# A change to a kernel

A Trainium2 kernel in raw Bass. Each change is traced through the code before it is run; then its result is given, and at the end why.

## The inputs

From the reference program:

~~~python
kernel_name = 'mk_lm_tower_d1_tok_ids1024_r4_5ae3b3'
~~~

The reference program's inputs, by name, type and shape:

~~~text
x: int32 [2, 2048]
L0_tok_U: float32 [25000, 64]
L0_tok_s: float32 [64]
L0_tok_Vt: float32 [64, 256]
L0_attn_keys: float32 [1, 1024, 256]
L0_attn_values: float32 [1, 1024, 256]
L0_attn_Wq_w: float32 [256, 256]
L0_attn_Wq_b: float32 [256]
L0_attn_Wk_w: float32 [256, 256]
L0_attn_Wk_b: float32 [256]
L0_attn_Wv_w: float32 [256, 256]
L0_attn_Wv_b: float32 [256]
L0_ffn_wg: float32 [256, 8]
L0_ffn_W: float32 [8, 256, 256]
L0_ffn_b: float32 [8, 256]
~~~

## The kernel

This version passes the check below. Parts that the changes do not touch are left out, as marked.

~~~python
# ... lines 1 to 5 stand in the diff
ACT = mybir.ActivationFunctionType
AX = mybir.AxisListType
F32 = mybir.dt.float32
BF16 = mybir.dt.bfloat16
I32 = mybir.dt.int32
P = 128
V, R = 25000, 64
H = 256
KC = H // P
B, S, T = 2, 2048, 1024
NH = 16
DH = H // NH
HG = 4
NG = NH // HG
SB = 512
NSB = S // SB
NBLK = B * NG * NSB
TT = T // P
J = 8
TG = P * J
NTG = B * S // TG
E = 8
CAP = B * S // E
EPS = 1e-5
SCALE = float(DH) ** -0.5
PIECES = (0, 0, 0, 1, 1, 2)
KPIECES = (0, 1, 2, 0, 1, 0)
KR = 16 * len(PIECES)
AHEAD = 13
# ... lines 35 to 40 stand in the diff
    def mark(self, ins):
        ins.then_inc(self.sem, 1)
        self.n += 1
        return self.n
    def link(self, ins):
        self.mark(ins)
        self.eng.wait_ge(self.sem, self.n)
def build(nc, x, U, s_rank, Vt, keys, values, Wq_w, Wq_b, Wk_w, Wk_b, Wv_w, Wv_b, wg, We, be, out):
    with ExitStack() as ctx:
        def sb(name, shape, dt=F32):
            return ctx.enter_context(nc.sbuf_tensor(name, shape, dt))
        def sem(name):
            return ctx.enter_context(nc.semaphore(name))
        q_dram = nc.dram_tensor("q_dram", (3, NBLK, HG * DH, SB), BF16).ap()
        k_dram = nc.dram_tensor("k_dram", (3, H, T), BF16).ap()
        a_dram = nc.dram_tensor("a_dram", (NBLK, P, SB), F32).ap()
        xd_dram = nc.dram_tensor("xd_dram", (E * CAP, PAY), F32).ap()
        rd_dram = nc.dram_tensor("rd_dram", (NBLK, HG, SB), F32).ap()
        res = sb("res", [P, NTG, J * H])
        kst = sb("kst", [P, NH * T], BF16)
        qst = sb("qst", [P, 4, HG, SB], BF16)
        vaug = sb("vaug", [P, NG, TT * HG * 32])
        vblk = sb("vblk", [P, TT, HG, 32])
        probs_area = sb("probs_area", [P, 2 * J * PAY])
        probs = probs_area[:, 0:4 * RING * SB].rearrange("p (r s) -> p r s", s=2 * SB)
        acc = sb("acc", [P, 2, SB])
# ... lines 67 to 74 left out
        idx = sb("idx", [P, NTG * J], I32)
        srank = sb("srank", [R, 1])
        vt = sb("vt", [R, H])
        bq = sb("bq", [P, KC])
        bk = sb("bk", [P, KC])
        bv = sb("bv", [1, H])
        wgs = sb("wgs", [P, KC, E])
        early = sb("early", [P, 7680])
# ... lines 83 to 89 stand in the diff
        ri = sb("ri", [P, J], I32)
        rt = sb("rt", [P, J])
        rstd = sb("rstd", [P, 2, J])
        eidi = sb("eidi", [P, E], I32)
        eid = sb("eid", [P, E])
        rank8 = sb("rank8", [P, E])
        tidi = sb("tidi", [P, J], I32)
        tid = sb("tid", [P, J])
# ... lines 98 to 110 left out
        sidx = sb("sidx", [P, NTG, J], I32)
        pay_area = sb("pay_area", [P, 2 * J * PAY])
        oidx = sb("oidx", [P, 4, HG], I32)
        empty = sb("empty", [P, 4, HG])
        nmr = sb("nmr", [P, 2, J])
        def view(k):
            return probs[:, 2 * k:2 * k + 2, :].rearrange("p a b -> p (a b)")
        y_v = view(0).rearrange("p (j h) -> p j h", j=J)
        yT_v = view(1).rearrange("p (k t) -> p k t", k=KC)
        q32_v = view(2).rearrange("p (k t) -> p k t", k=KC)
        r_v = view(3).rearrange("p (k t) -> p k t", k=KC)
        kst32 = kst[:, :].bitcast(F32)
        flat = probs[:, :, :].rearrange("p a b -> p (a b)")
        pay = [a[:, n * J * PAY:(n + 1) * J * PAY].rearrange("p (j h) -> p j h", j=J)
               for a in (pay_area, probs_area) for n in range(2)]
        x_load = [p[:, 0:HG] for p in pay]
# ... lines 127 to 132 stand in the diff
        rdb = [early[:, 4608:6656], vaug[:, 0:2].rearrange("p a b -> p (a b)")]
        y2T = [a.rearrange("p (k t) -> p k t", k=KC) for a in
               [rdb[0]] + 3 * [vaug[:, 2:4].rearrange("p a b -> p (a b)")]]
        xe_T = [vaug[:, 2 + n].rearrange("p (c t) -> p c t", c=KC) for n in range(2)]
        we_load = kst32[:, 0:4096].rearrange("p (e c h) -> p e c h", e=E, c=KC)
        we_T = kst32[:, 4096:8192].rearrange("p (e n) -> p e n", e=E)
        flat = res[:, :, :].rearrange("p g n -> p (g n)")
        y_out = flat[:, 0:4096].rearrange("p (e n h) -> p e n h", e=4, n=HG)
        y_sum = flat[:, 4096:6144].rearrange("p (e n h) -> p e n h", e=2, n=HG)
        bb = flat[:, 6144:7168].rearrange("p (e h) -> p e h", e=4)
        we_now = flat[:, 7168:8192].rearrange("p (e n) -> p e n", e=2)
        ps = ctx.enter_context(nc.psum_tensor("ps", [P, 8, 512], F32))
        MAX_BANK, PV_BANK = 3, 7
        EXP_BANK = (0, 1, 2, 1)
        EXP_BACK = (4, 2, 4, 2)
        names = """w_loaded c_loaded keys_loaded values_loaded idx_loaded const_made wT_ready wT_kept
            rows_gathered0 rows_gathered1 rows_gathered2 rows_gathered3 uT_ready uT_kept emb_ready
            prelude_rstd y_ready res_made turned turned_kept projected projected_kept q_split pieces_stored
            k_stacked ones_set ones_made n_chain q_pieces_stored
            q_loaded va_loaded vb_loaded scores_ready exp_done pv_done max_ready max_done max_chain
            mpc_ready mrow_ready m_loaded acc_ready acc_stored
            zeroed att_loaded0 att_loaded1 att_loaded2 att_loaded3 t_chain y2_ready tT_ready tT_kept lg_ready
            lg_shifted ex_ready cnt_ready pre_ready sidx_ready scattered x_loaded0 x_loaded1 x_loaded2 x_loaded3
            xT_ready xT_kept e_ready0 e_ready1 y_free0 y_free1 e_chain y_chain y_out_ready we_kept
            out_stored0 out_stored1 out_stored2 out_stored3 base_stored den_loaded we_loaded rden_ready rden_stored
            h2_ready num_scaled weT_ready weT_kept rstd_ready zset p_chain ohs sp_go pool_go pe_go dve_go""".split()
        sm = {n: sem(n) for n in names}
        def stand(eng, name):
            eng.sem_inc(sm[name], 1)
        block = ctx.enter_context(nc.Block())
        @block.sync
        def _(sp):
            sp.dma_start(idx[:, :].rearrange("p (b h j) -> p b h j", b=B, j=J),
# ... lines 166 to 168 left out
                if n == 1:
                    sp.dma_start(keys_in, keys.rearrange("o (n p) h -> p (o n) h", p=P)).then_inc(sm["keys_loaded"], 16)
            sp.dma_start(bq[:, :], Wq_b.rearrange("(c p) -> p c", p=P), allow_slow_non_contiguous=True).then_inc(sm["c_loaded"], 16)
            sp.dma_start(bk[:, :], Wk_b.rearrange("(c p) -> p c", p=P), allow_slow_non_contiguous=True).then_inc(sm["c_loaded"], 16)
            sp.dma_start(bv[:, :], Wv_b.rearrange("(o h) -> o h", o=1)).then_inc(sm["c_loaded"], 16)
            sp.dma_start(srank[:, :], s_rank.rearrange("(r o) -> r o", o=1), allow_slow_non_contiguous=True).then_inc(sm["c_loaded"], 16)
            sp.dma_start(vt[:, :], Vt).then_inc(sm["c_loaded"], 16)
            sp.dma_start(wgs[:, :, :], wg.rearrange("(c p) e -> p c e", p=P)).then_inc(sm["c_loaded"], 16)
# ... lines 177 to 183 stand in the diff
                             k_dram[pc].rearrange("(h i) t -> i h t", i=DH)).then_inc(sm["k_stacked"], 16)
            def store_q(g):
                sp.wait_ge(sm["q_split"], g + 2)
                for r in range(3):
                    for c in range(KC):
# ... lines 189 to 195 stand in the diff
                    sp.dma_start(qst[16 * r:16 * r + 16, ds(i % 4, 1)].rearrange("p o j s -> p (o j) s"),
                                 q_dram[pc, ds(i, 1)].rearrange("o (j i) s -> (o i) j s", i=DH)
                                 ).then_inc(sm["q_loaded"], 16)
            def load_v(i, half):
                n = HALF_V
                sp.dma_start(vblk[:, 4 * half:4 * half + 4].rearrange("p t j c -> p (t j c)"),
                             vaug[:, ds((i // NSB) % NG, 1), half * n:(half + 1) * n].rearrange("p o n -> p (o n)")
                             ).then_inc(sm["vb_loaded" if half else "va_loaded"], 16)
            def load_m(i):
                sp.wait_ge(sm["mrow_ready"], i + 1)
                for c in range(2):
                    row = qst[KR + c:KR + c + 1, ds(i % 4, 1)].rearrange("p o j (t q s) -> p (o j t) q s", q=4, s=32)
                    for q in range(4):
                        sp.dma_start(row[:, :, q, :], mrow[32 * q + 16 * c:32 * q + 16 * c + 16, :]
                                     ).then_inc(sm["m_loaded"], 16)
            HALF_V = 4 * HG * 32
            store_q(0)
            store_q(1)
            sp.wait_ge(sm["q_pieces_stored"], 2 * 12 * 16)
            for i in range(3):
                load_q(i)
                if i < 2:
                    sp.wait_ge(sm["q_loaded"], 96 * (i + 1))
            store_q(2)
            store_q(3)
            sp.wait_ge(sm["ones_set"], 2)
            sp.wait_ge(sm["projected_kept"], 8)
            load_v(0, 0)
            sp.wait_ge(sm["q_pieces_stored"], NTG * 12 * 16)
            load_m(0)
            def store_acc(i):
                sp.wait_ge(sm["acc_ready"], i + 1)
                sp.dma_start(a_dram[ds(i, 1)].rearrange("o p s -> (o p) s"),
                             acc[:, ds(i % 2, 1)].rearrange("p o s -> p (o s)")).then_inc(sm["acc_stored"], 16)
            def block_sp(i, first=False, more_q=True, more=True, mid=None, end=None):
                sp.wait_ge(sm["pv_done"], TT * i)
                load_v(i, 1)
                if not first:
                    store_acc(i - 1)
                if more_q:
                    sp.wait_ge(sm["scores_ready"], HG * TT * i)
                    sp.wait_ge(sm["q_loaded"], 96 * (i + 3))
                    load_q(i + 3)
                if more:
                    load_m(i + 1)
                    if mid:
                        mid()
                    sp.wait_ge(sm["pv_done"], TT * i + 4)
                    load_v(i + 1, 0)
                if end:
                    end()
            block_sp(0, first=True)
# ... lines 248 to 257 stand in the diff
                sp.wait_ge(sm["rden_ready"], b + 1)
                sp.dma_start(rd_dram[n * b:n * (b + 1)].rearrange("n j s -> (n j) s"), rden[64 * b:64 * b + 64]
                             ).then_inc(sm["rden_stored"], 16)
            def load_att(g):
                for q in range(2):
                    for j in range(HG):
                        p0 = 64 * q + DH * j
                        n0 = 8 * g + 4 * q
                        sp.dma_start(num[g % 2][p0:p0 + DH].rearrange("p (n s) -> p n s", n=4),
                                     a_dram[n0:n0 + 4, 32 * j:32 * j + DH].rearrange("n x s -> x n s")
# ... lines 268 to 270 left out
                for q in range(2):
                    for j in range(HG):
                        p0 = 64 * q + DH * j
                        n0 = 8 * g + 4 * q
                        sp.dma_start(rdb[g % 2][p0:p0 + DH].rearrange("p (n s) -> p n s", n=4),
                                     rd_dram[n0:n0 + 4, j].unsqueeze(0).broadcast_to([DH, 4, SB])
                                     ).then_inc(sm[f"att_loaded{g}"], 16)
            def store_base(g):
                sp.wait_ge(sm["h2_ready"], g + 1)
                sp.dma_start(out[g * TG:(g + 1) * TG].rearrange("(p j) h -> p j h", p=P), pay[g][:, :, H:2 * H]
                             ).then_inc(sm["base_stored"], 16)
            def att0():
                store_rden(0)
                load_att(0)
            def att1():
# ... lines 286 to 300 stand in the diff
            sp.wait_ge(sm["lg_ready"], 1)
            load_att(2)
            sp.dma_start(we_load, We.rearrange("e (c p) h -> p e c h", p=P)).then_inc(sm["we_loaded"], 16)
            load_att(3)
            store_base(2)
            store_base(3)
            sp.wait_ge(sm["scattered"], NTG * J * 16)
            def load_expert(e, par):
# ... lines 309 to 311 left out
            sp.wait_ge(sm["base_stored"], NTG * 16)
# ... lines 313 to 318 left out
        def _(pool):
# ... lines 320 to 326 left out
            ch.link(pool.iota(eidi[:, :], [[1, E]], 0, 0))
            ch.link(pool.iota(tidi[:, :], [[1, J]], 1, J))
            ch.link(pool.tensor_copy(identb[:, :], ident[:, :]))
            ch.link(pool.tensor_copy(eid[:, :], eidi[:, :]))
            ch.link(pool.tensor_copy(tid[:, :], tidi[:, :]))
            pool.tensor_scalar(rank8[:, :], eid[:, :], -1.0, float(E), ALU.mult, ALU.add).then_inc(sm["const_made"], 1)
            pool.wait_ge(sm["idx_loaded"], 16)
            for g in range(NTG):
# ... lines 335 to 340 stand in the diff
                pool.dma_start(xd_dram[n * CAP:(n + 1) * CAP, :].rearrange("(p j) h -> p (j h)", p=P), zeros
                               ).then_inc(sm["zeroed"], 16)
            pool.wait_ge(sm["zeroed"], 16 * E)
            for g in range(2):
                pool.wait_ge(sm[f"att_loaded{g}"], 16 * 16)
                pool.tensor_tensor(num[g], num[g], rdb[g], ALU.mult).then_inc(sm["num_scaled"], 1)
                pool.wait_ge(sm["num_scaled"], g + 1)
                pool.tensor_tensor(pay[g][:, :, H:2 * H], res[:, g].rearrange("p (j h) -> p j h", j=J),
                                   num[g].rearrange("p (j h) -> p j h", j=J), ALU.add).then_inc(sm["h2_ready"], 1)
            pool.wait_ge(sm["zeroed"], 16 * E)
            for g in range(NTG):
# ... lines 352 to 356 left out
            pool.wait_ge(sm["base_stored"], 16 * NTG)
            with pool.Fori(0, E // 4) as u:
                for par in range(4):
                    pool.wait_ge(sm["y_out_ready"], 4 * u + par + 1)
                    stand(pool, "pool_go")
                    for n in range(4):
                        pool.indirect_dma_start(
                            out, bass.IndirectOffsetOnAxis(ap=oidx[:, par, n:n + 1], axis=0), y_out[:, par, n], None,
                            bounds_check=B * S - 1, oob_is_err=False).then_inc(sm[f"out_stored{par}"], 16)
# ... lines 366 to 368 left out
        def _(pe):
            pe.wait_ge(sm["w_loaded"], 48)
            pe.wait_ge(sm["const_made"], 1)
            for n, w in enumerate((1, 0, 2)):
                for k in range(KC):
                    for c in range(KC):
                        mm = pe.transpose(ps[:, n, (k * KC + c) * P:(k * KC + c + 1) * P],
                                          wload[:, w, c, k * P:(k + 1) * P], ident[:, :])
                mm.then_inc(sm["wT_ready"], 1)
            def turn_rows(st, src):
                for m in range(4):
                    k, q = m // 2, m % 2
                    if m >= 2:
                        pe.wait_ge(sm["turned_kept"], 4 * st + m - 1)
                    elif st:
                        pe.wait_ge(sm["projected_kept"], 4 * (st - 1) + m + 3)
                    for n in range(4):
                        mm = pe.transpose(ps[:, 6 + m % 2, n * P:(n + 1) * P], src[:, 4 * q + n, k * P:(k + 1) * P], ident[:, :])
                    mm.then_inc(sm["turned"], 1)
            def project(st, w):
                pe.wait_ge(sm["turned_kept"], 4 * st + 4)
                for m in range(4):
                    if m >= 2:
                        pe.wait_ge(sm["projected_kept"], 4 * st + m - 1)
                    if w == 2:
                        for u in range(2):
                            n, o = 2 * m + u, ps[:, 6 + m % 2, u * H:(u + 1) * H]
                            for k in range(KC):
                                pe.matmul(o, yT_v[:, k, n * P:(n + 1) * P], wT[:, 2, k, :], start=(k == 0), stop=False)
                            mm = pe.matmul(o, ones[0:1, :], bv[:, :], start=False, stop=True)
                    else:
                        c, n = m // 2, m % 2
                        for k in range(KC):
                            mm = pe.matmul(ps[:, 6 + m % 2, :], wT[:, w, k, c * P:(c + 1) * P],
                                           yT_v[:, k, n * 512:(n + 1) * 512], start=(k == 0), stop=(k == 1))
                    mm.then_inc(sm["projected"], 1)
            def embed(g):
# ... lines 406 to 408 left out
                for q in range(2):
                    for n in range(4):
                        mm = pe.transpose(ps[0:R, q, n * P:(n + 1) * P], gemb[:, g, 4 * q + n, :], ident[:, :])
# ... lines 412 to 415 left out
                for j in range(J):
                    mm = pe.matmul(ps[:, 2 + j // 2, (j % 2) * H:(j % 2 + 1) * H], uT[:, j * P:(j + 1) * P], vt[:, :],
# ... lines 418 to 428 left out
            embed(0)
            pe.wait_ge(sm["values_loaded"], 16)
            turn_rows(1, values_in)
            pe.wait_ge(sm["ones_made"], 1)
            project(1, 2)
            for g in range(1, NTG):
                embed(g)
                token_group(g - 1)
            token_group(NTG - 1)
            pe.wait_ge(sm["k_stacked"], 6 * 16)
            pe.wait_ge(sm["ones_set"], 2)
            pe.wait_ge(sm["res_made"], NTG)
            pe.wait_ge(sm["projected_kept"], 4 * (NTG + 2))
            pe.wait_ge(sm["const_made"], 1)
            def maximum(m, t, gi, u):
                if t == 0 and u == 0:
                    pe.wait_ge(sm["q_loaded"], 96 * (m + 1))
                hg = (m // NSB) % NG
                j, half, st = 2 * (t % 2) + u // 2, u % 2, t // 2
                if not (isinstance(gi, int) and gi == 0):
                    pe.wait_ge(sm["max_done"], 4 * gi + u - 3)
                pe.matmul(ps[:, MAX_BANK + u, :],
                          qst[0:KR, ds(m % 4, 1), j, st * P:(st + 1) * P].rearrange("p o s -> p (o s)"),
                          kst[0:KR, ds((hg * HG + j) * T + half * 512, 512)],
                          start=True, stop=True).then_inc(sm["max_ready"], 1)
            def score(i, t, j):
                hg = (i // NSB) % NG
                n = HG * TT * i + HG * t + j + 1 - EXP_BACK[j]
                if not (isinstance(n, int) and n < 1):
                    pe.wait_ge(sm["exp_done"], n)
                pe.matmul(ps[:, EXP_BANK[j], :], kst[0:KR + 2, ds((hg * HG + j) * T + t * P, P)],
                          qst[0:KR + 2, ds(i % 4, 1), j, :].rearrange("p o s -> p (o s)"),
                          start=True, stop=True).then_inc(sm["scores_ready"], 1)
            def pv(i, t):
                pe.wait_ge(sm["exp_done"], HG * (TT * i + t + 1))
                if t == 0:
                    pe.wait_ge(sm["va_loaded"], 16 * (i + 1))
                    pe.wait_ge(sm["acc_ready"], i)
                if t == 4:
                    pe.wait_ge(sm["vb_loaded"], 16 * (i + 1))
                for j in range(HG):
                    mm = pe.matmul(ps[32 * j:32 * j + 32, PV_BANK, :], vblk[:, t, j, :],
# ... lines 471 to 473 left out
            def block_pe(i, first=False, ahead=TT, extra={}):
                pe.wait_ge(sm["m_loaded"], 128 * (i + 1))
                for t in range(TT):
# ... lines 477 to 479 left out
                    for step in "s0 m0 s1 s2 m1 pv s3 m2 m3".split():
# ... lines 481 to 493 left out
            with pe.Fori(0, (NBLK - 4) // 2) as u:
                for par in range(2):
                    block_pe(2 * u + par + 1)
            block_pe(NBLK - 3)
            block_pe(NBLK - 2, ahead=2 * TT - AHEAD)
            TURN_BANK = ((3, 4, 5, 6), (0, 1, 2, 4), (3, 5, 6, 7), (0, 1, 2, 4))
            def turn_y2(g):
                pe.wait_ge(sm["y2_ready"], g + 1)
                for k in range(KC):
                    for q in range(2):
                        for n in range(4):
                            mm = pe.transpose(ps[:, TURN_BANK[g][2 * k + q], n * P:(n + 1) * P],
                                              pay[g][:, 4 * q + n, k * P:(k + 1) * P], ident[:, :])
                        mm.then_inc(sm["tT_ready"], 1)
            def logits(g):
                pe.wait_ge(sm["tT_kept"], 4 * g + 4)
                for j in range(J):
                    for k in range(KC):
                        mm = pe.matmul(ps[:, TURN_BANK[g][0], j * E:(j + 1) * E], y2T[g][:, k, j * P:(j + 1) * P], wgs[:, k, :],
                                       start=(k == 0), stop=(k == 1))
                mm.then_inc(sm["lg_ready"], 1)
            def prefix(g):
                pe.wait_ge(sm["cnt_ready"], g + 1)
                bank = TURN_BANK[g][0]
                pe.matmul(ps[:, bank, 64:64 + E], upper[:, :], cnt[:, :], start=True, stop=True)
                pe.matmul(ps[:, bank, 80:80 + E], ones[:, :], cnt[:, :], start=True, stop=True).then_inc(sm["pre_ready"], 1)
            def turn_we(experts):
                for e in experts:
                    if e >= 3:
                        pe.wait_ge(sm["weT_kept"], e - 2)
                    for k in range(KC):
                        for c in range(KC):
                            mm = pe.transpose(ps[:, 5 + e % 3, (k * KC + c) * P:(k * KC + c + 1) * P],
                                              we_load[:, e, c, k * P:(k + 1) * P], ident[:, :])
                    mm.then_inc(sm["weT_ready"], 1)
# ... lines 529 to 531 left out
            block_pe(NBLK - 1, ahead=0, extra={1: last_maxima, 4: lambda: logits(0), 7: lambda: prefix(0)})
            pv(NBLK - 1, TT - 1)
            pe.wait_ge(sm["exp_done"], HG * TT * NBLK)
            turn_y2(1)
            logits(1)
            prefix(1)
            pe.wait_ge(sm["acc_ready"], NBLK)
            pe.wait_ge(sm["sidx_ready"], 1)
            turn_y2(2)
# ... lines 541 to 553 stand in the diff
                for par in range(4):
                    e, half = 4 * u + par, par % 2
                    pe.wait_ge(sm[f"y_free{half}"], 2 * u + par // 2 + 1)
                    pe.wait_ge(sm[f"x_loaded{par}"], 32 * u + 32)
                    for k in range(KC):
                        for n in range(4):
                            mm = pe.transpose(ps[:, 2 * half + k, n * P:(n + 1) * P], x_load[par][:, n, k * P:(k + 1) * P],
                                              ident[:, :])
# ... lines 562 to 564 left out
                    for n in range(4):
                        o = ps[:, 4 + 2 * half + n // 2, (n % 2) * H:(n % 2 + 1) * H]
                        for k in range(KC):
# ... lines 568 to 572 left out
        def _(act):
            act.wait_ge(sm["c_loaded"], 6 * 16)
            def keep_turned(st):
                if st:
                    act.wait_ge(sm["projected"], 4 * st)
                for m in range(4):
                    act.wait_ge(sm["turned"], 4 * st + m + 1)
                    act.activation(yT_dst(st, m), ps_turned(st, m), ACT.Copy).then_inc(sm["turned_kept"], 1)
            def yT_dst(st, m):
                k, q = m // 2, m % 2
                if st < 2:
                    return yT_v[:, k, q * 512:(q + 1) * 512]
                return yT_v[:, k].rearrange("p (t j) -> p j t", j=J)[:, 4 * q:4 * q + 4]
# ... lines 586 to 604 stand in the diff
                    act.wait_ge(sm["projected"], 4 + m + 1)
                    for u in range(2):
                        dst = vaug[:, :, :].rearrange("p g (t j c) -> p g t j c", t=TT, j=HG)[:, :, 2 * m + u, :, 0:DH]
                        ins = act.activation(dst, ps[:, 6 + m % 2, u * H:(u + 1) * H].rearrange("p (g j c) -> p g j c", g=NG, j=HG),
                                             ACT.Relu)
                    ins.then_inc(sm["projected_kept"], 1)
            def keep_u(g):
                if g:
                    act.wait_ge(sm["emb_ready"], g)
                for q in range(2):
                    act.wait_ge(sm["uT_ready"], 2 * g + q + 1)
                    act.activation(uT[:, q * 512:(q + 1) * 512], ps[0:R, q, :], ACT.Identity, scale=srank[:, 0:1]
                                   ).then_inc(sm["uT_kept"], 1)
            def norm_rows(g):
                act.wait_ge(sm["prelude_rstd"], g + 1)
                act.wait_ge(sm["turned"], 4 * (g + 1))
                for j in range(J):
                    ins = act.activation(y_v[:, j, :], ps[:, 2 + j // 2, (j % 2) * H:(j % 2 + 1) * H], ACT.Identity,
                                         bias=nmr[:, g % 2, j:j + 1], scale=rstd[:, g % 2, j:j + 1])
                ins.then_inc(sm["y_ready"], 1)
            keep_turned(0)
            keep_projected(0, bk)
            keep_u(0)
            keep_turned(1)
            keep_v()
            norm_rows(0)
# ... lines 631 to 638 stand in the diff
            def exps(i, t, first=False):
                for j in range(HG):
                    act.wait_ge(sm["scores_ready"], HG * (TT * i + t) + j + 1)
                    if not (isinstance(i, int) and i == 0 and t < RING) and j == 0:
                        act.wait_ge(sm["pv_done"], TT * i + t - RING + 1)
                    act.activation(probs[:, 2 * (t % RING) + j // 2, (j % 2) * SB:(j % 2 + 1) * SB],
                                   ps[:, EXP_BANK[j], :], ACT.Exp, scale=SCALE).then_inc(sm["exp_done"], 1)
                    if j == HG - 2 and t == 0 and not first:
                        keep_acc(i - 1)
            def keep_acc(i):
                act.wait_ge(sm["pv_done"], TT * (i + 1))
                if not (isinstance(i, int) and i < 2):
                    act.wait_ge(sm["acc_stored"], 16 * (i - 1))
                act.activation(acc[:, ds(i % 2, 1)].rearrange("p o s -> p (o s)"), ps[:, PV_BANK, :], ACT.Copy
                               ).then_inc(sm["acc_ready"], 1)
            def shares(g):
                act.wait_ge(sm["lg_shifted"], g + 1)
                act.activation(ex[:, :, :], lg[:, :, :], ACT.Exp).then_inc(sm["ex_ready"], 1)
# ... lines 657 to 663 left out
            with act.Fori(1, NBLK // 2 - 1) as u:
                for par in range(2):
                    block_act(2 * u + par)
            block_act(NBLK - 2)
            block_act(NBLK - 1, extra={6: lambda: shares(0)})
            keep_acc(NBLK - 1)
            def norm_act(g):
                act.wait_ge(sm["rstd_ready"], g + 1)
                for j in range(J):
                    ins = act.activation(pay[g][:, j, 0:H], pay[g][:, j, H:2 * H], ACT.Identity,
                                         bias=nmr[:, g % 2, j:j + 1], scale=rstd[:, g % 2, j:j + 1])
                ins.then_inc(sm["y2_ready"], 1)
            def keep_y2(g):
                act.wait_ge(sm["lg_ready"], g)
                for n in range(4):
                    act.wait_ge(sm["tT_ready"], 4 * g + n + 1)
                    act.activation(y2T[g][:, n // 2, (n % 2) * 512:(n % 2 + 1) * 512], ps[:, ((0, 1, 2, 4), (3, 5, 6, 7))[g == 2][n], :],
                                   ACT.Copy).then_inc(sm["tT_kept"], 1)
            def keep_we(experts):
                for e in experts:
                    act.wait_ge(sm["weT_ready"], e + 1)
                    act.activation(we_T[:, e], ps[:, 5 + e % 3], ACT.Copy).then_inc(sm["weT_kept"], 1)
            keep_y2(1)
            shares(1)
# ... lines 688 to 699 stand in the diff
                    act.wait_ge(sm[f"e_ready{half}"], 2 * (2 * u + par // 2))
                    act.activation(we_now[:, half], we_T[:, ds(e, 1)].rearrange("p o n -> p (o n)"), ACT.Copy
                                   ).then_inc(sm["we_kept"], 1)
                    for k in range(KC):
                        act.wait_ge(sm["xT_ready"], 2 * e + k + 1)
                        act.activation(xe_T[half][:, k], ps[:, 2 * half + k], ACT.Copy).then_inc(sm["xT_kept"], 1)
        @block.vector
        def _(dve):
            dve.memset(ones[:, :], 1.0).then_inc(sm["ones_made"], 1)
            for w in range(3):
                dve.wait_ge(sm["wT_ready"], w + 1)
                dve.tensor_copy(wT[:, (1, 0, 2)[w]].rearrange("p c h -> p (c h)"), ps[:, w, :]).then_inc(sm["wT_kept"], 1)
            dve.memset(vaug[:, :, :], 1.0).then_inc(sm["ones_set"], 1)
            dve.memset(base[:, :], 0.0).then_inc(sm["ones_made"], 1)
            early_chain = Chain(dve, sm["n_chain"])
            def rsqrt_steps(link, rstd):
                link(dve.tensor_scalar(std[:, :], mv[:, :, 1], EPS, None, ALU.add))
                link(dve.tensor_scalar(ri[:, :], std[:, :].bitcast(I32), 1, None, ALU.arith_shift_right))
                link(dve.tensor_scalar(rstd.bitcast(I32), ri[:, :], -1.0, float(0x5f3759df), ALU.mult, ALU.add))
                for _ in range(3):
                    link(dve.tensor_tensor(rt[:, :], rstd, rstd, ALU.mult))
                    link(dve.tensor_tensor(rt[:, :], rt[:, :], std[:, :], ALU.mult))
                    link(dve.tensor_scalar(rt[:, :], rt[:, :], -0.5, 1.5, ALU.mult, ALU.add))
# ... lines 723 to 731 stand in the diff
                    early_chain.mark(dve.bn_stats(stats[:, j, :], ps[:, 2 + j // 2, (j % 2) * H:(j % 2 + 1) * H]))
                dve.wait_ge(sm["n_chain"], early_chain.n)
                for j in range(J):
                    early_chain.mark(dve.bn_aggr(mv[:, j, :], stats[:, j, :]))
                dve.wait_ge(sm["n_chain"], early_chain.n)
                rsqrt_steps(early_chain.link, rstd[:, g % 2])
                dve.scalar_tensor_tensor(out=nmr[:, g % 2], in0=mv[:, :, 0], scalar=-1.0, in1=rstd[:, g % 2],
                                         op0=ALU.mult, op1=ALU.mult).then_inc(sm["prelude_rstd"], 1)
                dve.wait_ge(sm["prelude_rstd"], g + 1)
            def add_rows(g):
                dve.wait_ge(sm["y_ready"], g + 1)
                dve.tensor_tensor(res[:, g], ps[:, 2:6, :].rearrange("p b n -> p (b n)"), y_v.rearrange("p j h -> p (j h)"),
                                  ALU.add).then_inc(sm["res_made"], 1)
# ... lines 745 to 756 stand in the diff
                    dve.wait_ge(sm["max_done"], 4 * TT * (m + 1))
                    dve.tensor_tensor(mxb[:, :], mx[:, ds(m % 2, 1), 0, :].rearrange("p o c -> p (o c)"),
                                      mx[:, ds(m % 2, 1), 1, :].rearrange("p o c -> p (o c)"), ALU.max
                                      ).then_inc(sm["max_chain"], 1)
                elif u == 1:
                    dve.wait_ge(sm["max_chain"], 2 * m + 1)
                    dve.tensor_scalar(mpc[:, 0:16], mxb[:, :], -1.0, None, ALU.mult).then_inc(sm["max_chain"], 1)
                elif u == 2:
                    dve.wait_ge(sm["max_chain"], 2 * m + 2)
                    dve.scalar_tensor_tensor(out=mpc[:, 16:32], in0=mxb[:, :], scalar=-1.0, in1=mpc[:, 0:16],
                                             op0=ALU.mult, op1=ALU.subtract).then_inc(sm["mpc_ready"], 1)
# ... lines 768 to 772 left out
            def block_dve(m, first=False, after=None):
                for t in range(TT):
                    for u in range(4):
                        j, half, st = 2 * (t % 2) + u // 2, u % 2, t // 2
                        dve.wait_ge(sm["max_ready"], 4 * (TT * m + t) + u + 1)
                        col = 4 * j + st
                        dve.tensor_reduce(mx[:, ds(m % 2, 1), half, col:col + 1].rearrange("p o c -> p (o c)"),
                                          ps[:, MAX_BANK + u, :], AX.X, ALU.max).then_inc(sm["max_done"], 1)
# ... lines 781 to 786 left out
            with dve.Fori(1, NBLK // 2 - 1) as u2:
                for par in range(2):
                    block_dve(2 * u2 + par)
            def invert0(t):
                if t == 1:
                    dve.wait_ge(sm["den_loaded"], 16)
                if 1 <= t <= 4:
                    dve.reciprocal(rden[0:64, (t - 1) * P:t * P], rden[0:64, (t - 1) * P:t * P]).then_inc(sm["t_chain"], 1)
# ... lines 795 to 797 left out
            block_dve(NBLK - 2, after=invert0)
            block_dve(NBLK - 1)
            for u in range(4):
                combine(NBLK - 1, u)
            n_chain = [4]
            def mark(ins):
                n_chain[0] += 1
                ins.then_inc(sm["t_chain"], 1)
            def settle():
                dve.wait_ge(sm["t_chain"], n_chain[0])
            def link(ins):
                mark(ins)
                settle()
# ... lines 811 to 826 left out
            def norm_dve(g):
                for j in range(J):
                    mark(dve.tensor_scalar(pay[g][:, j, 0:H], pay[g][:, j, H:2 * H], mv[:, j, 0:1], rstd[:, g % 2, j:j + 1],
                                           ALU.subtract, ALU.mult))
# ... lines 831 to 838 left out
            def keep_y2_dve(g):
                dve.wait_ge(sm["num_scaled"], g + 1)
                for n in range(4):
                    dve.wait_ge(sm["tT_ready"], 4 * g + n + 1)
                    dve.tensor_copy(y2T[g][:, n // 2, (n % 2) * 512:(n % 2 + 1) * 512], ps[:, TURN_BANK[g][n], :]
# ... lines 844 to 846 left out
            def shift_logits(g):
                bank = TURN_BANK[g][0]
                dve.wait_ge(sm["lg_ready"], g + 1)
                lps = ps[:, bank, 0:J * E].rearrange("p (j e) -> p j e", j=J)
                link(dve.tensor_reduce(c1[:, :], lps, AX.X, ALU.max))
                dve.tensor_tensor(lg[:, :, :], lps, bj(c1), ALU.subtract).then_inc(sm["lg_shifted"], 1)
            def route(g):
# ... lines 854 to 867 left out
                link(dve.tensor_tensor(loc[:, 0, :], ps[:, bank, 64:64 + E], base[:, :], ALU.add))
                for j in range(1, J):
                    link(dve.tensor_tensor(loc[:, j, :], loc[:, j - 1, :], oh[:, j - 1, :], ALU.add))
                link(dve.tensor_tensor(base[:, :], ps[:, bank, 80:80 + E], base[:, :], ALU.add))
                link(dve.tensor_tensor(loc[:, :, :], loc[:, :, :], oh[:, :, :], ALU.mult))
                link(dve.tensor_reduce(c2[:, :], loc[:, :, :], AX.X, ALU.add))
                link(dve.tensor_scalar(kept[:, :], c2[:, :], float(CAP), None, ALU.is_lt))
                mark(dve.tensor_tensor(pay[g][:, :, 2 * H], c1[:, :], kept[:, :], ALU.mult))
                mark(dve.tensor_copy(pay[g][:, :, 2 * H + 1], tid[:, :]))
                link(dve.scalar_tensor_tensor(out=slot[:, :], in0=c3[:, :], scalar=float(CAP), in1=c2[:, :],
                                              op0=ALU.mult, op1=ALU.add))
                link(dve.tensor_scalar(c2[:, :], kept[:, :], float(-2 * E * CAP), float(2 * E * CAP), ALU.mult, ALU.add))
                dve.tensor_tensor(sidx[:, g], slot[:, :], c2[:, :], ALU.add).then_inc(sm["sidx_ready"], 1)
                link(dve.tensor_scalar(tid[:, :], tid[:, :], float(TG), None, ALU.add))
            statistics(0)
            norm_dve(0)
            statistics(1)
            keep_y2_dve(0)
# ... lines 886 to 892 stand in the diff
            residual(2)
            statistics(2)
            rstd_for_act(2)
            residual(3)
            statistics(3)
            rstd_for_act(3)
            shift_logits(2)
# ... lines 900 to 902 left out
            dve.wait_ge(sm["scattered"], 16 * NTG * J)
            dve.sem_inc(sm["y_free0"], 1)
            dve.sem_inc(sm["y_free1"], 1)
            with dve.Fori(0, E // 4) as u:
                for par in range(4):
# ... lines 908 to 911 left out
                    dve.tensor_scalar(empty[:, par], tok, 0.0, float(2 * B * S), ALU.is_equal, ALU.mult).then_inc(sm["e_chain"], 1)
# ... lines 913 to 915 left out
                    for n in range(2):
                        dve.wait_ge(sm[f"e_ready{half}"], 2 * (2 * u + par // 2) + n + 1)
                        dve.tensor_tensor(y_sum[:, half, 2 * n:2 * n + 2],
                                          ps[:, 4 + 2 * half + n].rearrange("p (n h) -> p n h", n=2),
# ... lines 920 to 931 left out
def kernel(**inputs):
    import numpy as _np
    import concourse.bacc as _bacc
    from concourse import mybir as _mybir
    from concourse.bass_utils import run_bass_kernel_spmd as _run
# ... lines 937 to 942 left out
    args.append(nc.dram_tensor("out_h", (B * S, H), _mybir.dt.float32, kind="ExternalOutput").ap())
    build(nc, *args)
    r = _run(nc, [arrays], core_ids=[0])
    return r.results[0]["out_h"].reshape(B, S, H)
~~~

## The check

Each version is built for the chip and then run in the instruction-level simulator with its race detector on. The run must end, and the outputs must be finite and agree with the reference within bounds. A version can fail by a data race, a semaphore race, a deadlock, NaN or inf, wrong values, a read of memory that it has not written, or a refusal by the build. The simulator fills memory that was never written with NaN and refuses most reads of bytes that still belong to an earlier tile. The race detector takes semaphore waits and drains, with what follows from them, as order. Queue order serves between TensorE's matmuls and transposes, except in the row-tile case below; on another engine it does not order a compute instruction's write after an earlier compute instruction's read, whatever the distance. It also counts as data races, when nothing orders them, two engines on one PSUM bank and 32-partition quadrant, reads included; two matmuls from different row tiles of one tiling mode into one bank and quadrant; and two Pool instructions in which different Q7 cores both read or both write the same 16 partitions, the cores being counted from each operand's start partition. A wait on an engine's compute instruction covers its earlier compute instructions. Most reads of SBUF or PSUM bytes last written under another tensor's name are refused, padding included.

## Change 1, to the kernel above

~~~diff
--- before.py
+++ after.py
@@ -1,5 +1,6 @@
 from contextlib import ExitStack
 import concourse.bass as bass
+import numpy as np
 from concourse import mybir
 from concourse.bass import ds
 ALU = mybir.AluOpType
@@ -35,6 +36,7 @@
 PAY = 2 * H + 2
 LAST = NBLK * TT
 RING = 4
+ONE_ONE = float(np.array([0x3F803F80], np.uint32).view(np.float32)[0])
 class Chain:
     def __init__(self, eng, sem):
         self.eng, self.sem, self.n = eng, sem, 0
@@ -83,7 +85,6 @@
         wload = early[:, 0:1536].rearrange("p (w c h) -> p w c h", w=3, c=KC)
         wT = early[:, 1536:3072].rearrange("p (w c h) -> p w c h", w=3, c=KC)
         uT = early[0:R, 3072:4096]
-        pieces = early[:, 4608:7680].bitcast(BF16).rearrange("p (r c t) -> p r c t", r=3, c=KC)
         stats = sb("stats", [P, J, 6])
         mv = sb("mv", [P, J, 2])
         std = sb("std", [P, J])
@@ -127,6 +128,10 @@
         zeros = pay_area[:, 0:HG * PAY]
         gemb = pay_area[:, HG * PAY:HG * PAY + NTG * J * R].rearrange("p (g j r) -> p g j r", g=NTG, j=J)
         keys_in = y_v
+        q32 = [q32_v, r_v]
+        pieces = [early[:, 4608:7680], pay_area[:, 2 * HG * PAY:2 * HG * PAY + 3072]]
+        pieces = [a.bitcast(BF16).rearrange("p (r c t) -> p r c t", r=3, c=KC) for a in pieces]
+        SLOT = (0, None, 1, 0, 1, 0)
         values_in = pay_area[:, 2 * HG * PAY:2 * HG * PAY + J * H].rearrange("p (j h) -> p j h", j=J)
         num = [early[:, 0:2048], early[:, 2048:4096]]
         rden = early[:, 4096:4608]
@@ -177,7 +182,7 @@
             sp.dma_start(values_in, values.rearrange("o (n p) h -> p (o n) h", p=P)).then_inc(sm["values_loaded"], 16)
             sp.wait_ge(sm["q_split"], 1)
             for r in range(3):
-                sp.dma_start(k_dram[r].rearrange("(c p) t -> p c t", p=P), pieces[:, r]).then_inc(sm["pieces_stored"], 16)
+                sp.dma_start(k_dram[r].rearrange("(c p) t -> p c t", p=P), pieces[0][:, r]).then_inc(sm["pieces_stored"], 16)
             sp.wait_ge(sm["pieces_stored"], 48)
             for r, pc in enumerate(KPIECES):
                 sp.dma_start(kst[16 * r:16 * r + 16, :].rearrange("p (h t) -> p h t", h=NH),
@@ -189,7 +194,7 @@
                         for hh in range(2):
                             n0 = (g // 2) * 16 + (g % 2) * 2 + (2 * c + hh) * 4
                             sp.dma_start(q_dram[r, n0:n0 + 2].rearrange("n p s -> p n s"),
-                                         pieces[64 * hh:64 * hh + 64, r, c].rearrange("p (n s) -> p n s", n=2)
+                                         pieces[SLOT[g + 2]][64 * hh:64 * hh + 64, r, c].rearrange("p (n s) -> p n s", n=2)
                                          ).then_inc(sm["q_pieces_stored"], 16)
             def load_q(i):
                 for r, pc in enumerate(PIECES):
@@ -248,10 +253,9 @@
             with sp.Fori(0, (NBLK - 6) // 2) as u:
                 for par in range(2):
                     block_sp(2 * u + par + 1)
-            def load_den(b):
-                n = NBLK // B
-                sp.wait_ge(sm["acc_stored"], 16 * n * (b + 1))
-                sp.dma_start(rden[64 * b:64 * b + 64], a_dram[n * b:n * (b + 1)].rearrange("n (j y) s -> (n j) y s", j=HG)[:, DH]
+            def load_den(lo, hi):
+                sp.wait_ge(sm["acc_stored"], 16 * hi)
+                sp.dma_start(rden[HG * lo:HG * hi], a_dram[lo:hi].rearrange("n (j y) s -> (n j) y s", j=HG)[:, DH]
                              ).then_inc(sm["den_loaded"], 16)
             def store_rden(b):
                 n = NBLK // B
@@ -286,15 +290,18 @@
                 sp.wait_ge(sm["vb_loaded"], 16 * (NBLK - 2))
                 load_att(1)
             def bases():
+                load_den(NBLK // B, NBLK - 1)
                 store_base(0)
                 store_base(1)
             block_sp(NBLK - 5)
-            block_sp(NBLK - 4, end=lambda: load_den(0))
+            block_sp(NBLK - 4, end=lambda: load_den(0, NBLK // B))
             block_sp(NBLK - 3, more_q=False, mid=att0, end=att1)
             block_sp(NBLK - 2, more_q=False)
             block_sp(NBLK - 1, more_q=False, more=False, end=bases)
+            sp.wait_ge(sm["acc_ready"], NBLK)
+            sp.dma_start(rden[P - HG:P], acc[DH:P:32, (NBLK - 1) % 2]).then_inc(sm["den_loaded"], 16)
             store_acc(NBLK - 1)
-            load_den(1)
+            sp.wait_ge(sm["acc_stored"], 16 * NBLK)
             sp.wait_ge(sm["pv_done"], TT * NBLK)
             sp.wait_ge(sm["num_scaled"], 2)
             store_rden(1)
@@ -335,6 +342,8 @@
                 for j in range(J):
                     pool.indirect_dma_start(gemb[:, g, j], None, U, bass.IndirectOffsetOnAxis(ap=idx[:, g * J + j:g * J + j + 1], axis=0)
                                             ).then_inc(sm[f"rows_gathered{g}"], 16)
+            pool.wait_ge(sm["const_made"], 1)
+            pool.memset(kst32[KR:KR + 32, :], ONE_ONE).then_inc(sm["ones_set"], 1)
             pool.wait_ge(sm["zset"], 1)
             pool.wait_ge(sm["k_stacked"], 6 * 16)
             for n in range(E):
@@ -541,13 +550,13 @@
             logits(2)
             pe.wait_ge(sm["we_loaded"], 16)
             turn_we((0, 1, 2))
+            prefix(2)
             pe.wait_ge(sm["sidx_ready"], 2)
             turn_y2(3)
             logits(3)
-            prefix(2)
-            turn_we((3, 4, 5))
+            turn_we((3, 4))
             prefix(3)
-            turn_we((6, 7))
+            turn_we((5, 6, 7))
             pe.wait_ge(sm["weT_kept"], E)
             pe.wait_ge(sm["sidx_ready"], NTG)
             with pe.Fori(0, E // 4) as u:
@@ -586,19 +595,19 @@
             def ps_turned(st, m):
                 src = ps[:, 6 + m % 2, :]
                 return src if st < 2 else src.rearrange("p (j t) -> p j t", j=4)
-            def keep_projected(st, bias):
-                if st:
-                    act.wait_ge(sm["q_split"], max(st - 1, 1))
-                    if st == 2:
+            def keep_projected(st, bias, chunks=range(4)):
+                if st > 2 and chunks[0] == 0:
+                    act.wait_ge(sm["q_split"], st - 2)
+                    if st == 3:
                         act.wait_ge(sm["pieces_stored"], 48)
                     else:
-                        act.wait_ge(sm["q_pieces_stored"], 12 * 16 * (st - 2))
-                for m in range(4):
+                        act.wait_ge(sm["q_pieces_stored"], 12 * 16 * (st - 3))
+                for m in chunks:
                     c, n = m // 2, m % 2
                     act.wait_ge(sm["projected"], 4 * st + m + 1)
-                    act.activation(q32_v[:, c, n * 512:(n + 1) * 512], ps[:, 6 + m % 2, :], ACT.Relu, bias=bias[:, c:c + 1])
-                    act.activation(pieces[:, 0, c, n * 512:(n + 1) * 512], ps[:, 6 + m % 2, :], ACT.Relu, bias=bias[:, c:c + 1]
-                                   ).then_inc(sm["projected_kept"], 1)
+                    act.activation(q32[SLOT[st]][:, c, n * 512:(n + 1) * 512], ps[:, 6 + m % 2, :], ACT.Relu, bias=bias[:, c:c + 1])
+                    act.activation(pieces[SLOT[st]][:, 0, c, n * 512:(n + 1) * 512], ps[:, 6 + m % 2, :], ACT.Relu,
+                                   bias=bias[:, c:c + 1]).then_inc(sm["projected_kept"], 1)
             def keep_v():
                 act.wait_ge(sm["ones_set"], 1)
                 for m in range(4):
@@ -631,8 +640,9 @@
             for g in range(1, NTG):
                 keep_u(g)
                 keep_turned(g + 1)
-                keep_projected(g + 1, bq)
+                keep_projected(g + 1, bq, range(0, 2))
                 norm_rows(g)
+                keep_projected(g + 1, bq, range(2, 4))
             keep_turned(NTG + 1)
             keep_projected(NTG + 1, bq)
             act.wait_ge(sm["q_split"], NTG + 1)
@@ -688,12 +698,11 @@
             norm_act(2)
             keep_y2(2)
             keep_we((0, 1, 2))
+            shares(2)
             norm_act(3)
             keep_y2(3)
-            shares(2)
-            keep_we((3, 4, 5))
             shares(3)
-            keep_we((6, 7))
+            keep_we((3, 4, 5, 6, 7))
             with act.Fori(0, E // 4) as u:
                 for par in range(4):
                     e, half = 4 * u + par, par % 2
@@ -723,9 +732,10 @@
                     link(dve.tensor_tensor(rstd, rstd, rt[:, :], ALU.mult))
             def split(st):
                 dve.wait_ge(sm["projected_kept"], 4 * st + 4)
-                early_chain.link(dve.tensor_tensor(r_v, q32_v, pieces[:, 0], ALU.subtract))
-                early_chain.link(dve.tensor_copy(pieces[:, 1], r_v))
-                dve.tensor_tensor(pieces[:, 2], r_v, pieces[:, 1], ALU.subtract).then_inc(sm["q_split"], 1)
+                v, pc = q32[SLOT[st]], pieces[SLOT[st]]
+                early_chain.link(dve.tensor_tensor(v, v, pc[:, 0], ALU.subtract))
+                early_chain.link(dve.tensor_copy(pc[:, 1], v))
+                dve.tensor_tensor(pc[:, 2], v, pc[:, 1], ALU.subtract).then_inc(sm["q_split"], 1)
             def row_statistics(g):
                 dve.wait_ge(sm["emb_ready"], g + 1)
                 for j in range(J):
@@ -745,12 +755,13 @@
             split(0)
             dve.memset(zeros, 0.0).then_inc(sm["zset"], 1)
             row_statistics(0)
-            dve.memset(kst[KR:KR + 32, :], 1.0).then_inc(sm["ones_set"], 1)
             add_rows(0)
             for g in range(1, NTG):
                 row_statistics(g)
+                if g > 1:
+                    split(g)
                 add_rows(g)
-                split(g + 1)
+            split(NTG)
             split(NTG + 1)
             def combine(m, u):
                 if u == 0:
@@ -886,7 +897,7 @@
             norm_dve(1)
             shift_logits(0)
             route(0)
-            dve.wait_ge(sm["den_loaded"], 32)
+            dve.wait_ge(sm["den_loaded"], 48)
             dve.reciprocal(rden[64:P], rden[64:P]).then_inc(sm["rden_ready"], 1)
             shift_logits(1)
             route(1)
~~~

### Trace

**Step 1. The diff by hunk.**
- numpy import and `ONE_ONE`, an fp32 constant with bits 0x3F803F80.
- `pieces` becomes two slots, `early[4608:7680]` and `pay_area[4112:7184]`. `q32` becomes `[q32_v, r_v]`, with `SLOT = (0, None, 1, 0, 1, 0)`.
- K stores read slot 0, and `store_q` reads `SLOT[g + 2]`.
- `load_den(lo, hi)`: three loads (rden 0:64, 64:124, 124:128), the last from `acc`. `den_loaded` goes to 48.
- Pool gets a memset of `kst32[96:128]` with an increment of `ones_set`. The DVE memset with the same increment goes.
- PE and ACT tail: `prefix(2)`, `turn_we`, `shares`, `keep_we` reordered.
- `keep_projected`: chunks, new thresholds on `q_split` and `q_pieces_stored`. ACT runs `norm_rows(g)` between the halves.
- `split` works in place. DVE now runs `split(g)` one trip later.

**Step 2. Sizes of the slots.** PAY = 514, so `zeros` is 0:2056, `gemb` 2056:4104, slot 1 is 4112:7184 of 8224. As bf16 that is 6144 = 3·2·1024. It overlaps `values_in` (4112:6160). The PE's `turn_rows(1, values_in)` reads end before `project(2, ...)`, and ACT writes slot 1 only after `wait_ge(projected, 9)`. A wait on a PE instruction covers its earlier ones. Closed.

**Step 3. In-place split.** `v = v - pc[0]`, `pc[1] = bf16(v)`, `pc[2] = v - pc[1]`. The first two go through `early_chain.link`, so each result is waited for. The arithmetic equals the former one with `r_v`. Are the `probs` views free when exps begin? ACT waits `q_split` >= NTG + 1 = 5. The splits are 0, 2, 3, 4, 5, so five increments.

**Step 4. Reuse of slots.** st=2 writes slot 1 first, with no predecessor to wait for beyond step 2. st=3 writes slot 0: `q_split` >= 1 and `pieces_stored` 48 cover K. st=4 writes slot 1: `q_split` >= 2 (split(2)) and `q_pieces_stored` >= 192 (`store_q(0)`). st=5 writes slot 0: `q_split` >= 3 and 384. The thresholds name the right users.

Can other increments meet 192? `store_q(1)` is issued at `q_split` 3. split(3) needs only `projected_kept` 16, which waits `q_split` 1 and `pieces_stored`, not `store_q(0)`'s completion. Formerly keep_projected(3) itself waited for 192, so store_q(1) could not be out. Now 24 DMAs can be in flight on one semaphore while ACT waits for 192. The Trainium skill's DMA page says completion is not FIFO per issuing engine, and two DMAs in flight on one semaphore can fill each other's count. Against this, `keep_acc(i)` waits `acc_stored` 16(i-1) while store i-1 may be out, and that form stands in code that passes. So the detector may tolerate increments of one queue. This stays a possible fault, not a certain one.

**Step 5. The moved ones memset.** Operand: GpSimd writes SBUF partitions 96 to 127, 8192 fp32 words. Each word holds two bf16 1.0 values, so the bytes are right. The k_stacked DMAs write rows 0:96 only, so the partitions are disjoint.

Who waits on `ones_set`? SP and PE wait for 2, which needs both increments whatever the order. ACT does `act.wait_ge(sm["ones_set"], 1)` in `keep_v`, before writing `vaug[..., 0:DH]`. That wait is meant for `dve.memset(vaug[:, :, :], 1.0).then_inc(sm["ones_set"], 1)`.

Formerly both increments came from DVE, the vaug memset first, so value 1 could only mean vaug. Now the second comes from Pool after `const_made` (Pool's own), `idx_loaded` and the issue of 32 gathers. Does anything printed put Pool's memset after the DVE's? Pool's `zset` wait, the first printed one on DVE, comes after the memset. None closes it.

Could Pool's increment be kept behind ACT's wait instead? No Pool wait before it depends on ACT. So value 1 can be Pool's alone or DVE's alone: a wait that different increments can meet.

**Step 6. Is vaug ordered with ACT by another route?** Before keep_v ACT waits `projected` 4 and `turned` 8. These reach DVE through wT copies at most, which DVE issues before the vaug memset. `ones_made` 1 on PE is the `ones` memset, also earlier. `keep_v` has no wait on `q_split`. So if Pool's increment came first, ACT would write vaug beside the memset. By length the DVE memset (4096 words) probably ends well before Pool's, which stands behind the gathers, so the values would come out right in a run. The semaphore ambiguity remains on every schedule.

**Step 7. den path.** load_den(0,16) waits 256. load_den(16,31) waits 496 and fills rows 64:124. `acc[DH:P:32, 1]` is partitions 16, 48, 80, 112, matching row 32j+16 and rows 124+j. SP waits `acc_ready` 32 first, and block 31 uses acc slot 1. The partition step is in dim 0 of a DMA, which the DMA page takes the partition from. DVE's wait for 48 needs all three loads. `invert0` waits for 16: the second load needs block 30's acc, whose scores depend on maxima combined earlier, and `store_rden(0)` stands between on SP. Closed.

**Step 8. Order in the loops.** DVE: stats(1), add(1), stats(2), split(2), add(2), stats(3), split(3), add(3), split(4), split(5). split(2) needs `projected_kept` 12, which ACT finishes in its g=1 trip after norm_rows(1). That needs only `prelude_rstd` 2 from stats(1). ACT's g=3 trip needs `q_split` 2, given before add_rows(2). PE's chunk m=2 needs `projected_kept` 4st+1, given by the first half. The printed lines show no cycle; token_group is left out.

**Step 9. Tail.** `prefix(2)` waits `cnt_ready` 3, from route(2), which needs `shares(2)`, now before norm_act(3). It uses bank 3, while we turns use 5, 6, 7 and turn_y2(3) uses 0, 1, 2, 4. turn_we 3, 4 wait `weT_kept` 1, 2, met by keep_we(0,1,2). Then prefix(3) needs shares(3), before keep_we(3..7), and experts 5 to 7 follow. No cycle.

**Step 10. Weighing.** The `ones_set` wait at 1 with unordered increments from DVE and Pool holds on every schedule and is met early. The count on `q_pieces_stored` is a second, possible fault of the same class, met later. The vaug write race follows from the first and would show only if the detector credits Pool's increment. The forecast is a semaphore race at `keep_v`.

Verdict before the run: it fails with a semaphore race (chance of passing: 7 in 100).

### Result

The version failed with a semaphore race.

~~~text
SemaphoreRace: Activation (I-3899) waits for semaphore $125 ones_set >= 1, which can be met by DVE (I-4906) (incremented it to 1) and also by Pool (I-829) (incremented it to 2): on hardware the wait may pass after either.
~~~

## Trying a fix

Step 5 found it: Activation's `ones_set >= 1` in `keep_v` is met by DVE's `vaug` memset or Pool's `kst32` memset. Pool must increment after DVE. Step 4's `q_pieces_stored` count has the same slip: nothing keeps `store_q(1)` behind `store_q(0)`'s 192.

~~~diff
--- before.py
+++ after.py
@@ -216,4 +216,5 @@
             HALF_V = 4 * HG * 32
             store_q(0)
+            sp.wait_ge(sm["q_pieces_stored"], 12 * 16)
             store_q(1)
             sp.wait_ge(sm["q_pieces_stored"], 2 * 12 * 16)
@@ -344,4 +345,5 @@
                                             ).then_inc(sm[f"rows_gathered{g}"], 16)
             pool.wait_ge(sm["const_made"], 1)
+            pool.wait_ge(sm["ones_set"], 1)
             pool.memset(kst32[KR:KR + 32, :], ONE_ONE).then_inc(sm["ones_set"], 1)
             pool.wait_ge(sm["zset"], 1)
~~~

Pool's increment now follows DVE's, so only the `vaug` memset can meet the wait for 1. DVE reaches it with only `const_made` needed from Pool, so no cycle arises. The SP wait for 192 puts `store_q(1)` after the increments that ACT counts; the existing wait for 384 does so for `store_q(2)`. The remaining risk is a second fault in the reordered groups or tail, some lines of which are left out. Chance of passing: 80 in 100.

The patched version passed the check.

The run confirms that both waits together pass; neither was run alone, nor on a chip. The patch cures the race. It gives up the overlap of Pool's `kst32` memset with DVE's `vaug` memset, and issuing `store_q(1)` while `store_q(0)` is in flight. A place to recheck by the same rule is `keep_acc`: no printed wait on `acc_stored` holds `store_acc(i - 1)` behind completion of the store before it, which ACT counts there. The check passes it as it stands.

## Why change 1 failed

The rule that decides the case, borne out by the message, is that, where the increments are of equal size as here, a wait for a count is safe only if every increment it does not count is ordered after the wait, or after the increments that it counts. Before the change DVE made both increments, the `vaug` memset first, which gave the second half of that rule.

A chip could be harmed: the Trainium skill's overview says that engines run in parallel and synchronize only through semaphores. If Pool incremented first, DVE's 1.0 could overwrite ACT's values. In the run shown DVE incremented first; the other order was not run.

The trace in hindsight. Step 5 decided it, and holds: it set the two producers beside ACT's wait and found no order between them. Step 6's timing estimate is a guess, and its account of what precedes `keep_v` rests partly on left-out lines. The first result does not settle step 4's doubt about `q_pieces_stored`. Recounted, each `store_q` issues 3·2·2 = 12 DMAs, and ACT's wait for 192 could run with `store_q(1)` in flight. The patched version adds an SP wait between the two stores, so its pass does not show whether the checker would have refused the shared count. By the rule on DMA increments the hazard is real, since nothing is ordered across the DMA engines. The pass supports steps 8 and 9 on the absence of a deadlock.

To carry over. When an instruction that increments a semaphore moves to another engine, recheck every wait on that semaphore below the full count: it may have relied on the old engine's order to say which producer had finished.
